# A change to a kernel

A Trainium2 kernel in Tile for eight cores. Each change is traced through the code before it is run; then its result is given, and at the end why.

## The inputs

From the reference program:

~~~python
kernel_name = 'mk_adj_preln_d2_adj_r2_4a18cd'
_drawn_inputs = setup_float32
def setup_float32(seed: int=0):
    np.random.seed(seed)
    _w = jnp.asarray
    def _rec_inputs():
        import jax
        import jax.numpy as jnp
        _gk = jax.random.key(0)
        x = -0.0005207 + 1.001 * jax.random.normal(jax.random.fold_in(_gk, 1), (2048, 256), jnp.float32)
        _w = (1.0 + jnp.arange(2048, dtype=jnp.float32)) ** (-0.5)
        _w = _w / _w.mean()
        _pij = jnp.clip(0.0078125 * _w[:, None] * _w[None, :], 0.0, 1.0)
        _a = jax.random.uniform(jax.random.fold_in(_gk, 2), (2048, 2048)) < _pij
        _af = _a.astype(jnp.float32)
        adj = _af
        return (x, adj)
    x, adj = _rec_inputs()
    def _L0_gnn_setup():
        import jax, jax.numpy as jnp
        import numpy as np
        N = 2048
        INPUT_DIM = 256
        KEY_DIM = 64
        OUT_DIM = 256
        N_HEADS = 8
        IDENTITY_BIAS = 0.01
        MASK_VAL = 1e+16
        def _xavier(key, shape, gain=np.sqrt(2.0)):
            std = gain * np.sqrt(2.0 / (shape[-2] + shape[-1]))
            return jax.random.normal(key, shape, dtype=jnp.float32) * np.float32(std)
        key = jax.random.key(0)
        kx, ka, kk, kq, kv, ko = jax.random.split(key, 6)
        node_matrix = jax.random.normal(kx, (N, INPUT_DIM), dtype=jnp.float32)
        adjacency_matrix = jax.random.bernoulli(ka, 0.01, (N, N)).astype(jnp.float32)
        Wks = _xavier(kk, (N_HEADS, INPUT_DIM, KEY_DIM))
        Wqs = _xavier(kq, (N_HEADS, INPUT_DIM, KEY_DIM))
        Wvs = _xavier(kv, (N_HEADS, INPUT_DIM, KEY_DIM))
        Wo = _xavier(ko, (N_HEADS, KEY_DIM, OUT_DIM))
        return {'node_matrix': node_matrix, 'adjacency_matrix': adjacency_matrix, 'Wks': Wks, 'Wqs': Wqs, 'Wvs': Wvs, 'Wo': Wo}
    _L0_gnn_all = _L0_gnn_setup()
    _L0_gnn_in = {k: v for k, v in _L0_gnn_all.items() if k in ('Wks', 'Wqs', 'Wvs', 'Wo')}
    del _L0_gnn_all
    def _L1_gnn_setup():
        import jax, jax.numpy as jnp
        import numpy as np
        EPS = 1e-08
        key = jax.random.key(0)
        k1, k2, k3, k4 = jax.random.split(key, 4)
        N, IN, OUT = (4096, 256, 256)
        x = jax.random.normal(k1, (N, IN), dtype=jnp.float32)
        adj = jax.random.uniform(k2, (N, N), dtype=jnp.float32)
        W = jax.random.normal(k3, (OUT, IN), dtype=jnp.float32) * (1.0 / np.sqrt(IN))
        b = jax.random.normal(k4, (OUT,), dtype=jnp.float32) * 0.01
        return {'x': x, 'adj': adj, 'W': W, 'b': b}
    _L1_gnn_all = _L1_gnn_setup()
    _L1_gnn_in = {k: v for k, v in _L1_gnn_all.items() if k in ('W', 'b')}
    del _L1_gnn_all
    return {'x': x, 'adj': adj, 'L0_gnn_Wks': _L0_gnn_in['Wks'], 'L0_gnn_Wqs': _L0_gnn_in['Wqs'], 'L0_gnn_Wvs': _L0_gnn_in['Wvs'], 'L0_gnn_Wo': _L0_gnn_in['Wo'], 'L1_gnn_W': _L1_gnn_in['W'], 'L1_gnn_b': _L1_gnn_in['b']}
def setup_float32(seed=0):
    import zlib
    import numpy as np
    out = dict(_drawn_inputs(seed))
    spreads = {}
    factors = {'L1_gnn_b': 8.0}
    for name, (base, spread) in spreads.items():
        noise = np.random.default_rng([zlib.crc32(name.encode()), seed]).standard_normal(out[name].shape)
        drawn = base * np.exp(spread * noise) if base else spread * noise
        out[name] = jnp.asarray(drawn.astype(out[name].dtype))
    for name, factor in factors.items():
        out[name] = (out[name] * factor).astype(out[name].dtype)
    return out
def setup_inputs():
    return {k: jnp.asarray(v).astype(jnp.bfloat16) for k, v in setup_float32(0).items()}
~~~

## The kernel

This version passes the check below.

~~~python
import math
import concourse.bass as bass
from concourse import mybir
from concourse.libnrt import PhysicalAddress, get_dma_mask_from_physical, logical_to_physical_core_id
BF = mybir.dt.bfloat16
F32 = mybir.dt.float32
ACT = mybir.ActivationFunctionType
ALU = mybir.AluOpType
GROUPS = [list(range(8))]
N, D, H, KD = 2048, 256, 8, 64
ROWS = 256
NP = 4
CUT = 160
VW = KD + 1
POOL_MASKS = (5, 7, 10, 12, 15, 17, 20, 22, 24, 27)
VC = 2 * 2 * VW
def input_shard_spec():
    rows = ("core_a", "core_b", "hbm")
    return {"x": (rows, None), "adj": (rows, None)}
def kernel(tc, ins, outs):
    nc = tc.nc
    out = outs[0]
    x_d, adj_d = ins["x"], ins["adj"]
    wk_d, wq_d, wv_d, wo_d = (ins["L0_gnn_" + k] for k in ("Wks", "Wqs", "Wvs", "Wo"))
    w_d, b_d = ins["L1_gnn_W"], ins["L1_gnn_b"]
    pid = nc.vector.partition_id()
    nc.scalar.preload_act_table_set("natural_log_exp_and_others")
    with (
        tc.sbuf_pool(name="const", bufs=1) as cp,
        tc.sbuf_pool(name="work", bufs=3) as wp,
        tc.psum_pool(name="psum", bufs=1) as pp,
    ):
        kr = [[cp.tile([128, 8, ROWS // n], BF, name=f"kr{i}_{j}") for j in range(n)] for i, n in enumerate((2, 1, 1, 1))]
        kr_tiles = [k for ks in kr for k in ks]
        vr = [cp.tile([128, 8, VC], BF, name=f"vr{i}") for i in range(NP)]
        hr = [[(a, b, cp.tile([128, 8, b - a + (0 if a else 2)], BF, name=f"hr{i}_{a}")) for a, b in parts]
              for i, parts in enumerate((((0, D),), ((0, CUT), (CUT, D))))]
        hr_tiles = [part[2] for parts in hr for part in parts]
        recs = cp.tile([128, 2, NP, 2], F32, name="recs")
        ones = cp.tile([128, 1], BF, name="ones")
        half = cp.tile([128, 1], F32, name="half")
        orr = [cp.tile([128, 8, D], BF, name=f"orr{i}") for i in range(2)]
        shared = [*kr_tiles, *vr, *hr_tiles, *orr]
        x_sb = cp.tile([128, 2, 2, D], BF, name="x_sb")
        wl = {nm: cp.tile([128, H, 2 * KD], BF, name="w" + nm) for nm in "kqv"}
        lnd = cp.tile([128, 4], F32, name="lnd")
        wl2 = {nm: cp.tile([128, 2, 2 * KD], BF, name="w2" + nm) for nm in "kq"}
        wr = {nm: [cp.tile([128, 2, n], BF, name=f"r{nm}{n}") for n in (128, 384)] for nm in "kq"}
        adj_sb = [cp.tile([128, N], BF, name=f"adj{t}") for t in range(2)]
        wo_sb = cp.tile([128, NP, 2, D], BF, name="wo_sb")
        wo_mean = cp.tile([128, NP, 1], F32, name="wo_mean")
        ssq = cp.tile([128, 1], F32, name="ssq")
        w_sb = cp.tile([128, 2, D], BF, name="w_sb")
        b_sb = cp.tile([128, D], BF, name="b_sb")
        bias = cp.tile([128, 2, 128], BF, name="bias")
        edges = cp.tile([128, 2, 128], BF, name="edges")
        zeros = cp.tile([128, 128], BF, name="zeros")
        ident = cp.tile([128, 128], BF, name="ident")
        eyeb = cp.tile([128, 128], BF, name="eyeb")
        eps = cp.tile([128, 2], F32, name="eps")
        ks = [cp.tile([128, ROWS], BF, name=f"ks{i}") for i in range(NP)]
        vs = cp.tile([128, NP, 2, 2, VW], BF, name="vs")
        qs = [cp.tile([128, 2, 128], BF, name=f"qs{c}") for c in range(NP)]
        hn = cp.tile([128, 2, D], BF, name="hn")
        hT = [cp.tile([128, 2, 128], BF, name=f"hT{t}") for t in range(2)]
        AT = [cp.tile([128, 16, 128], BF, name=f"AT{t}") for t in range(2)]
        raw = cp.tile([128, 2, 128], BF, name="raw")
        delta = cp.tile([128, 2, 128], BF, name="delta")
        minus = cp.tile([128, 1], BF, name="minus")
        deg = cp.tile([128, 2], F32, name="deg")
        dis = cp.tile([128, 2], F32, name="dis")
        wT = cp.tile([128, 2, D], BF, name="wT")
        xb = cp.tile([128, 2, D], F32, name="xb")
        def load_w(nm, src, eng, h0, h1):
            dst = wl2[nm] if h1 == 2 else wl[nm]
            eng.dma_start(out=dst[:, 0:h1 - h0, :], in_=src[h0:h1, :, :].rearrange("h (p i) k -> p h (i k)", i=2))
        def reorder_w(nm, part, eng):
            src, n = ((wl2[nm], 2), (wl[nm], 6))[part]
            eng.tensor_copy(out=wr[nm][part][:].rearrange("p i (h k) -> p h i k", h=n),
                            in_=src[:, 0:n, :].rearrange("p h (i k) -> p h i k", i=2))
        def load_adj(t):
            nc.sync.dma_start(out=adj_sb[t][:], in_=adj_d[t * 128:(t + 1) * 128, :])
        def hold(t):
            nc.gpsimd.memset(t, 0.0)
        def layernorm_stats(src, name):
            st = wp.tile([128, 6], F32, name="st" + name)
            nc.vector.bn_stats(st[:], src)
            mv = wp.tile([128, 2], F32, name="mv" + name)
            nc.vector.bn_aggr(mv[:], st[:])
            return mv
        def rsqrt(dst, src, eps_ap):
            ln = wp.tile(list(src.shape), F32, name="ln")
            nc.scalar.activation(ln[:], src, ACT.Ln, bias=eps_ap)
            nc.scalar.activation(dst, ln[:], ACT.Exp, scale=-0.5)
        def keys(c, r, kt):
            if len(kr[c]) == 2:
                return kr[c][kt % 2][r, kt // 2, :]
            return kr[c][0][r, kt // 2, (kt % 2) * 128:(kt % 2) * 128 + 128]
        def slow_rows(t, gather):
            bias = wp.tile([128, N], F32, name="slow_bias", bufs=1)
            adjm = wp.tile([128, N], BF, name="slow_adj", bufs=1)
            nc.vector.tensor_copy(out=adjm[:], in_=adj_sb[t][:])
            own = bass.ds(pid * ROWS + t * 128, 128)
            nc.vector.tensor_tensor(out=adjm[:, own], in0=adjm[:, own], in1=ident[:], op=ALU.max)
            nc.vector.tensor_scalar(out=bias[:], in0=adjm[:], scalar1=-1.0, scalar2=1e16, op0=ALU.add, op1=ALU.mult)
            eye = wp.tile([128, 128], F32, name="slow_eye", bufs=1)
            nc.vector.tensor_scalar_mul(out=eye[:], in0=ident[:], scalar1=0.01)
            nc.vector.tensor_tensor(out=bias[:, own], in0=bias[:, own], in1=eye[:], op=ALU.add)
            x1 = pp.tile([128, D], F32, name="slow_x1", tag="tr")
            nc.tensor.matmul(x1[:], ident[:], x_sb[:, t, 0, :], start=True, stop=False)
            for c in range(NP):
                att = wp.tile([128, 2, KD], BF, name="slow_att")
                for hh in range(2):
                    S = wp.tile([128, N], F32, name="slow_s", bufs=1)
                    for j in range(4):
                        ps = pp.tile([128, 512], F32, name="slow_sc", tag="sc", bufs=3)
                        r = slice(hh * 64, hh * 64 + 64)
                        for k in range(4):
                            nc.tensor.matmul(ps[:, k * 128:(k + 1) * 128], qs[c][r, t, :], keys(c, r, 4 * j + k),
                                             start=True, stop=True, tile_position=(hh * 64, 0), skip_group_check=True)
                        cols = slice(512 * j, 512 * j + 512)
                        nc.vector.scalar_tensor_tensor(out=S[:, cols], in0=ps[:], scalar=KD ** -0.5, in1=bias[:, cols],
                                                       op0=ALU.mult, op1=ALU.add)
                    top = wp.tile([128, 1], F32, name="slow_top")
                    nc.vector.tensor_reduce(out=top[:], in_=S[:], axis=mybir.AxisListType.X, op=ALU.max)
                    neg = wp.tile([128, 1], F32, name="slow_neg")
                    nc.vector.tensor_scalar_mul(out=neg[:], in0=top[:], scalar1=-1.0)
                    p = wp.tile([128, N], BF, name="slow_p", bufs=1)
                    nc.scalar.activation(p[:], S[:], ACT.Exp, bias=neg[:])
                    pT = wp.tile([128, 16, 128], BF, name="slow_pt", bufs=1)
                    for g in range(2):
                        tp = pp.tile([128, 8, 128], BF, name="slow_tp", tag="sc", bufs=3)
                        for k in range(8):
                            nc.tensor.transpose(tp[:, k, :], p[:, (8 * g + k) * 128:(8 * g + k + 1) * 128], ident[:])
                        nc.vector.tensor_copy(out=pT[:, 8 * g:8 * g + 8, :], in_=tp[:])
                    a = pp.tile([128, VW], F32, name="slow_av", tag="av")
                    for kt in range(16):
                        o = ((kt % 2) * 2 + hh) * VW
                        nc.tensor.matmul(a[:], pT[:, kt, :], vr[c][:, kt // 2, o:o + VW], start=kt == 0, stop=kt == 15)
                    rec = wp.tile([128, 1], F32, name="slow_rec")
                    nc.vector.reciprocal(rec[:], a[:, KD:VW])
                    nc.vector.tensor_scalar_mul(out=att[:, hh, :], in0=a[:, 0:KD], scalar1=rec[:])
                tp = pp.tile([128, 128], BF, name="slow_atp", tag="sc", bufs=3)
                nc.tensor.transpose(tp[:], att[:].rearrange("p h k -> p (h k)"), ident[:])
                attT = wp.tile([128, 128], BF, name="slow_attT")
                nc.vector.tensor_copy(out=attT[:], in_=tp[:])
                nc.tensor.matmul(x1[:], attT[:], wo_sb[:, c, 0, :], start=False, stop=c == 3)
            mv = layernorm_stats(x1[:], "s")
            ln = wp.tile([128, 1], F32, name="slow_ln")
            nc.scalar.activation(ln[:], mv[:, 1:2], ACT.Ln, bias=eps[:, 0:1])
            sc = wp.tile([128, 1], F32, name="slow_rs")
            nc.scalar.activation(sc[:], ln[:], ACT.Exp, scale=-0.5, bias=lnd[:, 2 + t:3 + t])
            xm = wp.tile([128, D], F32, name="slow_xm")
            nc.vector.tensor_scalar(out=xm[:], in0=x1[:], scalar1=mv[:, 0:1], scalar2=0.0, op0=ALU.subtract, op1=ALU.max)
            nc.vector.tensor_scalar_mul(out=hn[:, t, :], in0=xm[:], scalar1=sc[:])
            tp = pp.tile([128, 2, 128], BF, name="slow_htp", tag="sc", bufs=3)
            for d in range(2):
                nc.tensor.transpose(tp[:, d, :], hn[:, t, d * 128:(d + 1) * 128], ident[:])
            nc.vector.tensor_copy(out=hT[t][:], in_=tp[:])
            hw = pp.tile([128, D], F32, name="slow_hw", tag="sc", bufs=3)
            for d in range(2):
                nc.tensor.matmul(hw[:], hT[t][:, d, :], wT[:, d, :], start=d == 0, stop=d == 1)
            for a, b, dst in hr[t]:
                h1 = wp.tile([128, dst.shape[2]], BF, name=f"slow_h1_{t}{a}", bufs=1)
                nc.vector.memset(h1[:], 0.0)
                nc.vector.tensor_copy(out=h1[:, 0:b - a], in_=hw[:, a:b])
                gather(dst, h1[:])
            nc.vector.tensor_tensor(out=xb[:, t, :], in0=x1[:], in1=b_sb[:], op=ALU.add)
        with (
            tc.collective(replica_groups=GROUPS, shared_outs=[t[:] for t in shared], sems=len(shared)) as cc,
            tc.manual_schedule(),
        ):
            sem = {id(t): s for t, s in zip(shared, cc.sems)}
            def gather(dst, src):
                inc = cc.remote_dma_broadcast_einops(dst[:], src, remote_sem=sem[id(dst)], repeat="R p f -> S p R f")
                cc.wait_inc(sem[id(dst)], inc, acquire=[dst[:]])
            def warm_up(n, src, tag):
                ps = pp.tile([128, 128], F32, name="warm", tag=tag, bufs=3 if tag == "sc" else 1)
                for _ in range(n):
                    nc.tensor.matmul(ps[:], src, src, start=True, stop=True)
            nc.sync.dma_start(out=x_sb[:, :, 0, :], in_=x_d[:, :].rearrange("(t p) d -> p t d", p=128))
            load_w("k", wk_d, nc.scalar, 0, 2)
            load_w("q", wq_d, nc.scalar, 0, 2)
            load_adj(0)
            load_w("k", wk_d, nc.sync, 2, 8)
            load_w("q", wq_d, nc.scalar, 2, 8)
            nc.gpsimd.memset(ones[:], 1.0)
            nc.gpsimd.memset(half[:], -0.5)
            nc.gpsimd.memset(minus[:], -1.0)
            nc.vector.memset(eps[:, 0:1], 1e-5)
            nc.vector.memset(eps[:, 1:2], 1e-8)
            nc.gpsimd.memset(ident[:], 0.0)
            nc.gpsimd.affine_select(out=ident[:], in_=ident[:], compare_op=ALU.not_equal, fill=1.0, base=0,
                                    pattern=[[-1, 128]], channel_multiplier=1)
            nc.vector.memset(zeros[:], 0.0)
            nc.gpsimd.memset(vs[:], 1.0)
            nc.gpsimd.tensor_scalar(out=eyeb[:], in0=ident[:], scalar1=math.exp(0.01), scalar2=0.0, op0=ALU.mult, op1=ALU.add)
            for t in range(2):
                nc.gpsimd.memset(orr[t][:], 0.0)
            mvs = [layernorm_stats(x_sb[:, t, 0, :], f"a{t}") for t in range(2)]
            rss = []
            for t in range(2):
                rs = wp.tile([128, 1], F32, name=f"rs{t}")
                rsqrt(rs[:], mvs[t][:, 1:2], eps[:, 0:1])
                rss.append(rs)
            def normal_rows(t):
                nc.vector.tensor_scalar(out=hn[:, t, :], in0=x_sb[:, t, 0, :], scalar1=mvs[t][:, 0:1], scalar2=rss[t][:],
                                        op0=ALU.subtract, op1=ALU.mult)
            normal_rows(0)
            reorder_w("k", 0, nc.vector)
            normal_rows(1)
            warm_up(30, zeros[:], "sc")
            for t in range(2):
                hp = pp.tile([128, 2, 128], BF, name="hp", tag="sc", bufs=3)
                for i in range(2):
                    nc.tensor.transpose(hp[:, i, :], hn[:, t, i::2], ident[:])
                nc.vector.tensor_scalar_max(out=hT[t][:], in0=hp[:], scalar1=0.0)
            def project_k0(t):
                ps = pp.tile([128, 128], F32, name="pjk0", tag="tr" if t else "av")
                for i in range(2):
                    nc.tensor.matmul(ps[:], wr["k"][0][:, i, :], hT[t][:, i, :], start=i == 0, stop=i == 1)
                nc.scalar.copy(ks[0][:, t * 128:(t + 1) * 128], ps[:])
                gather(kr[0][t], ks[0][:, t * 128:(t + 1) * 128])
            def project(nm, c):
                ps = pp.tile([128, ROWS], F32, name="pj" + nm, tag="av" if nm == "k" or c == 2 else "tr")
                for t in range(2):
                    for i in range(2):
                        nc.tensor.matmul(ps[:, t * 128:(t + 1) * 128], wr[nm][c > 0][:, i, max(c - 1, 0) * 128:max(c, 1) * 128],
                                         hT[t][:, i, :], start=i == 0, stop=i == 1)
                return ps
            def project_k(c, eng):
                ps = project("k", c)
                if eng is nc.scalar:
                    eng.copy(ks[c][:], ps[:])
                else:
                    eng.tensor_copy(out=ks[c][:], in_=ps[:])
            def project_q(c):
                ps = project("q", c)
                nc.vector.tensor_copy(out=qs[c][:], in_=ps[:].rearrange("p (t q) -> p t q", t=2))
            def transpose_adj(t, k0, n, eng, pieces=1):
                ps = pp.tile([128, n, 128], BF, name="tp", tag="tr" if t else "sc", bufs=1 if t else 3)
                for k in range(n):
                    nc.tensor.transpose(ps[:, k, :], adj_sb[t][:, (k0 + k) * 128:(k0 + k + 1) * 128], ident[:])
                m = n // pieces
                for j in range(pieces):
                    dst, src = AT[t][:, k0 + j * m:k0 + (j + 1) * m, :], ps[:, j * m:(j + 1) * m, :]
                    if eng is nc.scalar:
                        eng.copy(dst, src)
                    else:
                        eng.tensor_copy(out=dst, in_=src)
            def diagonal(t):
                return AT[t][:, bass.ds(pid * 2 + t, 1), :]
            def patch_adj(t):
                nc.vector.tensor_copy(out=raw[:, t:t + 1, :], in_=diagonal(t))
                nc.vector.tensor_tensor(out=diagonal(t), in0=raw[:, t:t + 1, :], in1=eyeb[:].unsqueeze(1), op=ALU.max)
            def patch_delta(t):
                nc.vector.tensor_tensor(out=delta[:, t:t + 1, :], in0=diagonal(t), in1=raw[:, t:t + 1, :], op=ALU.subtract)
            def project_v(t, tag):
                ps = pp.tile([128, H, KD], F32, name="vp", tag=tag, bufs=3 if tag == "sc" else 1)
                for i in range(2):
                    nc.tensor.matmul(ps[:], hT[t][:, i, :], wl["v"][:, :, i * KD:(i + 1) * KD],
                                     start=i == 0, stop=i == 1)
                return ps
            def store_v(ps, t, eng):
                dst, src = vs[:, :, t, :, 0:KD], ps[:].rearrange("p (c h) k -> p c h k", c=NP)
                if eng is nc.scalar:
                    eng.copy(dst, src)
                else:
                    eng.tensor_copy(out=dst, in_=src)
            def send_v(c):
                gather(vr[c], vs[:, c, :, :, :].rearrange("p t h w -> p (t h w)"))
            def send_k(c):
                gather(kr[c][0], ks[c][:])
            def count_degrees(t):
                ps = pp.tile([128, 1], F32, name="dg", tag="tr")
                for kt in range(16):
                    nc.tensor.matmul(ps[:], AT[t][:, kt, :], ones[:], start=kt == 0, stop=False)
                nc.tensor.matmul(ps[:], delta[:, t, :], minus[:], start=False, stop=True)
                return ps
            def store_degrees(t, ps):
                nc.vector.tensor_copy(out=deg[:, t:t + 1], in_=ps[:])
            project_k0(0)
            project_k0(1)
            reorder_w("q", 0, nc.vector)
            hold(wl["v"][0:1, 0, 0:1])
            load_w("v", wv_d, nc.sync, 0, 8)
            transpose_adj(0, 0, 8, nc.scalar)
            project_q(0)
            reorder_w("k", 1, nc.vector)
            transpose_adj(0, 8, 8, nc.vector)
            project_k(1, nc.scalar)
            send_k(1)
            patch_adj(0)
            patch_delta(0)
            steps = [(t, c, g) for t in range(2) for c in range(NP) for g in range(4)]
            P, av, atT, wo = {}, {}, {}, {}
            def key_tiles(s):
                t, c, g = steps[s]
                if s < 4:
                    return [2 * (4 * (g % 2) + k) + g // 2 for k in range(4)]
                return [4 * g + k for k in range(4)]
            def pieces(s):
                return [slice(0, 4)] if s < 31 else [slice(0, 2), slice(2, 4)]
            def scores(s):
                t, c, g = steps[s]
                ps = pp.tile([128, 2, 4, 128], F32, name="sc", tag="sc", bufs=3)
                if s == 31:
                    for hh in range(2):
                        nc.tensor.matmul(ps[:, hh, 2:4, :], ident[:], bias[:], start=True, stop=False, skip_group_check=True)
                for k in range(4):
                    kt = key_tiles(s)[k]
                    for hh in range(2):
                        r = slice(hh * 64, hh * 64 + 64)
                        nc.tensor.matmul(ps[:, hh, k, :], keys(c, r, kt), qs[c][r, t, :],
                                         start=s < 31, stop=True, tile_position=(hh * 64, 0), skip_group_check=s == 31)
                p = wp.tile([128, 2, 4, 128], BF, name="p", bufs=12)
                for k in pieces(s):
                    nc.scalar.activation(p[:, :, k], ps[:, :, k], ACT.Exp, scale=KD ** -0.5)
                P[s] = p
            def mask(s):
                t, c, g = steps[s]
                p = P[s]
                k0 = key_tiles(s)[0]
                m = AT[t][:, k0:k0 + 7:2, :] if s < 4 else AT[t][:, k0:k0 + 4, :]
                m = m.unsqueeze(1).broadcast_to([128, 2, 4, 128])
                for k in pieces(s)[:1]:
                    eng = nc.gpsimd if s in POOL_MASKS else nc.vector
                    eng.tensor_tensor(out=p[:, :, k], in0=p[:, :, k], in1=m[:, :, k], op=ALU.mult)
            def values(s):
                t, c, g = steps[s]
                p = P.pop(s)
                if g == 0:
                    av[t, c] = pp.tile([128, 2, VW], F32, name="av", tag="tr" if (t, c) == (1, 3) else "av")
                a = av[t, c]
                for k in range(4):
                    kt = key_tiles(s)[k]
                    for hh in range(2):
                        o = ((kt % 2) * 2 + hh) * VW
                        nc.tensor.matmul(a[:, hh, :], p[:, hh, k, :], vr[c][:, kt // 2, o:o + VW],
                                         start=kt == 0 and hh == 0, stop=kt == 15, skip_group_check=True)
            def reciprocals(t, c):
                nc.vector.reciprocal(recs[:, t, c, :].unsqueeze(2), av[t, c][:, :, KD:VW])
            def scale_att(t, c, eng):
                a = av.pop((t, c))
                rec = recs[:, t, c, :]
                att = wp.tile([128, 2, KD], BF, name="att")
                if eng is nc.scalar:
                    for hh in range(2):
                        eng.activation(att[:, hh, :], a[:, hh, 0:KD], ACT.Copy, scale=rec[:, hh:hh + 1])
                else:
                    eng.tensor_tensor(out=att[:], in0=a[:, :, 0:KD], in1=rec.unsqueeze(2).broadcast_to([128, 2, KD]), op=ALU.mult)
                atT[t, c] = att
            def normalise(t, c):
                reciprocals(t, c)
                scale_att(t, c, nc.vector)
            def transpose_att(t, c, eng=nc.vector):
                if (t, c) == (1, 2):
                    tp = tails[1][:, 1, 0:128]
                else:
                    tp = pp.tile([128, 128], BF, name="atp", tag="tr")[:]
                nc.tensor.transpose(tp, atT[t, c][:].rearrange("p h k -> p (h k)"), ident[:])
                atT[t, c] = tp
                if eng is not None:
                    copy_att(t, c, eng)
            def copy_att(t, c, eng):
                tp = atT[t, c]
                attT = wp.tile([128, 128], BF, name="attT", bufs=5)
                if eng is nc.scalar:
                    eng.copy(attT[:], tp)
                else:
                    eng.tensor_copy(out=attT[:], in_=tp)
                atT[t, c] = attT
            def project_out(t, cs, part=0):
                if t not in wo:
                    wo[t] = pp.tile([128, t + 1, D], F32, name="wo", tag="av" if t else "tr")
                if t == 1 and cs[0] == 0:
                    nc.tensor.matmul(wo[t][:, part, :], ident[:], x_sb[:, t, part, :], start=part == 1, stop=False, skip_group_check=True)
                for c in cs:
                    nc.tensor.matmul(wo[t][:, part, :], atT[t, c][:], wo_sb[:, c, part, :], start=t == 0 and c == 0, stop=c == 3,
                                     skip_group_check=True)
            xT, row = {}, {}
            def project_out_transposed(t, cs):
                if t not in xT:
                    xT[t] = tails[0][:].rearrange("p (d q) -> p d q", d=2)
                    for d in range(2):
                        nc.tensor.matmul(xT[t][:, d, :], x_sb[:, t, 1, d * 128:(d + 1) * 128], ident[:], start=d == 0, stop=False,
                                         skip_group_check=True)
                for c in cs:
                    for d in range(2):
                        nc.tensor.matmul(xT[t][:, d, :], wo_sb[:, c, 1, d * 128:(d + 1) * 128], atT[t, c][:], start=False, stop=c == 3,
                                         skip_group_check=True)
            def relu_first():
                xm = wp.tile([128, D], BF, name="xm0")
                nc.gpsimd.tensor_scalar(out=xm[:], in0=wo[0][:], scalar1=row[0][:, 0:1], scalar2=0.0, op0=ALU.subtract, op1=ALU.max)
                xT[0] = xm
            def transpose_first():
                ps = tails[1][:, 0, 0:256].rearrange("p (d q) -> p d q", d=2)
                for d in range(2):
                    nc.tensor.transpose(ps[:, d, :], xT[0][:, d * 128:(d + 1) * 128], ident[:])
                xm = wp.tile([128, 2, 128], BF, name="xm")
                nc.scalar.copy(xm[:], ps)
                xT[0] = xm
            def relu_rows(t):
                xm = wp.tile([128, 2, 128], BF, name="xm")
                for d in range(2):
                    nc.vector.tensor_scalar_max(out=xm[:, d, :], in0=xT[t][:, d, :], scalar1=0.0)
                xT[t] = xm
            def project_rows(t):
                hw = pp.tile([128, D], F32, name="hw", tag="sc", bufs=3)[:] if t else tails[2][:]
                nc.tensor.matmul(hw, xT[t][:, 0, :], wT[:, 0, :], start=True, stop=False, skip_group_check=True)
                for a, b, _ in hr[t]:
                    nc.tensor.matmul(hw[:, a:b], xT[t][:, 1, :], wT[:, 1, a:b], start=False, stop=True, skip_group_check=True)
                xT[t] = hw
            def keep_rows():
                x1 = cp.tile([128, D], F32, name="x1")
                nc.vector.tensor_tensor(out=x1[:], in0=wo[0][:, 0, :], in1=x_sb[:, 0, 0, :], op=ALU.add)
                wo[0] = x1
            def row_stats(t):
                row[t] = layernorm_stats(wo[t][:], "b")
            def row_scale(t):
                sc = wp.tile([128, 1], F32, name="sc1")
                if t == 0:
                    mv = row[0]
                    ve = wp.tile([128, 1], F32, name="ve")
                    nc.gpsimd.tensor_tensor(out=ve[:], in0=mv[:, 1:2], in1=eps[:, 0:1], op=ALU.add)
                    nc.gpsimd.tensor_tensor(out=ve[:], in0=ve[:], in1=half[:], op=ALU.pow)
                    nc.gpsimd.tensor_tensor(out=sc[:], in0=ve[:], in1=dis[:, 0:1], op=ALU.mult)
                else:
                    sq = wp.tile([128, D], F32, name="sq")
                    nc.scalar.activation(sq[:], wo[1][:, 1, :], ACT.Square, accum_out=ssq[:])
                    ln = wp.tile([128, 1], F32, name="lnv")
                    nc.scalar.activation(ln[:], ssq[:], ACT.Ln, bias=eps[:, 0:1], scale=1.0 / D)
                    nc.scalar.activation(sc[:], ln[:], ACT.Exp, scale=-0.5, bias=lnd[:, 2 + t:3 + t])
                row[t] = sc
            cnts = {}
            def row_counts(t):
                h1 = [wp.tile([128, dst.shape[2]], BF, name=f"h1_{t}{a}", bufs=1) for a, _, dst in hr[t]]
                w = hr[t][0][1]
                nc.vector.memset(h1[0][:, w + 1:w + 2], 0.0)
                low = wp.tile([128, 8], F32, name="low")
                rec = recs[:, t, :, :].rearrange("p c h -> p (c h)")
                nc.vector.tensor_scalar(out=low[:], in0=rec, scalar1=1e20, scalar2=None, op0=ALU.is_lt)
                good = wp.tile([128, 8], F32, name="good")
                nc.vector.scalar_tensor_tensor(out=good[:], in0=rec, scalar=1e-30, in1=low[:], op0=ALU.is_gt, op1=ALU.mult,
                                               accum_out=h1[0][:, w:w + 1])
                cnts[t] = h1
            def row_send(t):
                sc = row[t]
                for (a, b, dst), h1 in zip(hr[t], cnts[t]):
                    if a:
                        nc.vector.tensor_scalar_mul(out=h1[:, 0:b - a], in0=xT[t][:, a:b], scalar1=sc[:])
                    else:
                        nc.scalar.activation(h1[:, 0:b], xT[t][:, 0:b], ACT.Copy, scale=sc[:])
                for (a, b, dst), h1 in zip(hr[t], cnts[t]):
                    gather(dst, h1[:])
            def restore(t):
                nc.vector.tensor_copy(out=diagonal(t), in_=raw[:, t:t + 1, :])
            def add_bias():
                nc.gpsimd.tensor_tensor(out=xb[:, 0, :], in0=wo[0][:], in1=b_sb[:], op=ALU.add)
                nc.vector.tensor_tensor(out=xb[:, 1, :], in0=wo[1][:, 0, :], in1=b_sb[:], op=ALU.add)
            def degree_scale(t):
                nc.gpsimd.tensor_tensor(out=lnd[:, t:t + 1], in0=deg[:, t:t + 1], in1=eps[:, 1:2], op=ALU.add)
                nc.gpsimd.tensor_tensor(out=dis[:, t:t + 1], in0=lnd[:, t:t + 1], in1=half[:], op=ALU.pow)
            def log_scales():
                nc.scalar.activation(lnd[:, 2:4], dis[:], ACT.Ln)
            G = {}
            def spread(kh, it, Rs):
                if it not in G:
                    halves = ((0, CUT, "sc"), (CUT, D, "sc" if it else "tr"))
                    G[it] = [(a, b, pp.tile([128, b - a], F32, name="gps", tag=tag, bufs=3 if tag == "sc" else 1))
                             for a, b, tag in halves]
                for a, b, ps in G[it]:
                    for ha, hb, src in hr[kh]:
                        lo, hi = max(a, ha), min(b, hb)
                        for R in Rs if lo < hi else ():
                            nc.tensor.matmul(ps[:, lo - a:hi - a], AT[it][:, 2 * R + kh, :], src[:, R, lo - ha:hi - ha],
                                             start=kh == 0 and R == 0, stop=kh == 1 and R == 7, skip_group_check=True)
            def transpose_w():
                ps = pp.tile([128, 2, D], BF, name="wtp", tag="tr")
                for o in range(2):
                    for d in range(2):
                        nc.tensor.transpose(ps[:, d, o * 128:(o + 1) * 128], w_sb[:, o, d * 128:(d + 1) * 128], ident[:])
                nc.vector.tensor_copy(out=wT[:], in_=ps[:])
            def centre_x():
                nc.vector.tensor_scalar(out=x_sb[:, 1, 1, :], in0=x_sb[:, 1, 0, :], scalar1=mvs[1][:, 0:1], scalar2=None,
                                        op0=ALU.subtract)
            def mean_wo(c):
                nc.vector.tensor_reduce(out=wo_mean[:, c, :], in_=wo_sb[:, c, 0, :], axis=mybir.AxisListType.X, op=ALU.add)
            def scale_mean():
                nc.vector.tensor_scalar(out=wo_mean[:], in0=wo_mean[:], scalar1=1.0 / D, scalar2=None, op0=ALU.mult)
            def centre_wo(cs):
                for c in cs:
                    nc.vector.tensor_scalar(out=wo_sb[:, c, 1, :], in0=wo_sb[:, c, 0, :], scalar1=wo_mean[:, c, :], scalar2=None,
                                            op0=ALU.subtract)
            extra = {}
            def at(s, *fns):
                extra.setdefault(s, []).extend(fns)
            def late_loads():
                hold(wo_sb[0:1, 0, 0, 0:1])
                nc.sync.dma_start(out=wo_sb[:, :, 0, :], in_=wo_d[:, :, :].rearrange("(c h2) k o -> (h2 k) c o", h2=2))
                hold(w_sb[0:1, 0, 0:1])
                nc.sync.dma_start(out=w_sb[:], in_=w_d[:, :].rearrange("(t p) d -> p t d", p=128))
                hold(b_sb[0:1, 0:1])
                nc.sync.dma_start(out=b_sb[:], in_=b_d[:].unsqueeze(0).broadcast_to([128, D]))
            def project_values():
                for t in range(2):
                    store_v(project_v(t, "tr"), t, nc.vector)
            def late_adj():
                hold(adj_sb[1][0:1, 0:1])
                load_adj(1)
            at(0, lambda: reorder_w("q", 1, nc.vector), lambda: project_k(2, nc.vector), lambda: send_k(2))
            at(1, lambda: project_q(1))
            at(2, project_values, lambda: send_v(0), late_adj, lambda: project_k(3, nc.vector), lambda: send_v(1), lambda: send_k(3),
               lambda: send_v(2), lambda: send_v(3), late_loads)
            at(9, centre_x)
            for c in range(NP):
                at(18 + c, lambda c=c: mean_wo(c))
            at(17, transpose_w)
            at(21, scale_mean, lambda: last_degrees())
            at(22, lambda: centre_wo([0, 1]))
            at(24, lambda: centre_wo([2, 3]))
            at(4, lambda: project_q(2))
            at(5, lambda: store_degrees(0, count_degrees(0)))
            at(6, lambda: project_q(3))
            for j in range(4):
                at((11, 12, 14, 15)[j], lambda j=j: transpose_adj(1, 4 * j, 4, nc.vector))
            def patch_second():
                patch_adj(1)
            def last_degrees():
                store_degrees(1, count_degrees(1))
            def when(s):
                n = s + (7 if s < 4 else 6 if s < 24 else 5 if s < 26 else 4 if s < 28 else 3 if s < 31 else 2)
                return n + 1 if s % 4 == 0 and 0 < s < 28 else n + (s == 28)
            at(17, lambda: degree_scale(0))
            order = {}
            for s in range(32):
                order.setdefault(when(s), []).append(s)
            order_done = {v for n, vs in order.items() if n < 31 for v in vs}
            for t in range(2):
                for c in range(NP):
                    e = when(16 * t + 4 * c + 3)
                    if t == 1 and c >= 2:
                        continue
                    extra.setdefault(e, []).insert(0, lambda t=t, c=c: normalise(t, c))
                    if (t, c) != (1, 1):
                        at(e + 2, lambda t=t, c=c: transpose_att(t, c))
                    if c == 3:
                        at(e + 3, lambda: project_out(0, [0, 1, 2, 3]))
                        at(e + 3, lambda: row_counts(0))
                        at(e + 4, keep_rows)
                        at(e + 7, lambda: row_stats(0))
            at(16, patch_second)
            def bias_edges():
                nc.vector.tensor_scalar(out=edges[:], in0=AT[1][:, 14:16, :], scalar1=1.0, scalar2=-1.0, op0=ALU.min, op1=ALU.add)
            def bias_diagonal():
                nc.vector.tensor_scalar(out=bias[:], in0=AT[1][:, 14:16, :], scalar1=1.0, scalar2=0.01 * KD ** 0.5, op0=ALU.is_gt, op1=ALU.mult)
            def bias_sum():
                nc.vector.scalar_tensor_tensor(out=bias[:], in0=edges[:], scalar=1e16, in1=bias[:], op0=ALU.mult, op1=ALU.add)
            at(19, bias_edges)
            at(20, bias_diagonal)
            at(23, bias_sum)
            at(20, lambda: patch_delta(1))
            for s in range(31):
                scores(s)
                if s == 30:
                    scores(31)
                    transpose_att(1, 1, None)
                for v in order.get(s, ()):
                    values(v)
                for f in extra.get(s, ()):
                    f()
                if s >= 2:
                    mask(s - 2)
            tails = [pp.tile([128, D], F32, name="tail0", tag="sc", bufs=3), pp.tile([128, 2, 1024], BF, name="tail1", tag="sc", bufs=3),
                     pp.tile([128, D], F32, name="tail2", tag="sc", bufs=3)]
            relu_first()
            row_scale(0)
            degree_scale(1)
            mask(29)
            copy_att(1, 1, nc.vector)
            for v in range(24, 28):
                if v not in order_done:
                    values(v)
            mask(30)
            mask(31)
            reciprocals(1, 2)
            scale_att(1, 2, nc.vector)
            values(28)
            values(29)
            transpose_first()
            values(30)
            project_out_transposed(1, [])
            values(31)
            project_rows(0)
            reciprocals(1, 3)
            scale_att(1, 3, nc.vector)
            transpose_att(1, 2, nc.vector)
            row_send(0)
            log_scales()
            project_out(1, [0, 1], 1)
            transpose_att(1, 3)
            restore(0)
            restore(1)
            project_out_transposed(1, [0, 1, 2])
            project_out(1, [2, 3], 1)
            project_out_transposed(1, [3])
            relu_rows(1)
            row_counts(1)
            row_scale(1)
            project_rows(1)
            project_out(1, [0, 1, 2, 3])
            row_send(1)
            add_bias()
            spread(0, 0, range(8))
            spread(0, 1, range(4))
            def finish(t, sums, send):
                ob = wp.tile([128, D], BF, name="ob")
                for a, b, ps in sums:
                    nc.vector.scalar_tensor_tensor(out=ob[:, a:b], in0=ps[:], scalar=dis[:, t:t + 1], in1=xb[:, t, a:b],
                                                   op0=ALU.mult, op1=ALU.add)
                send(orr[t], ob[:])
            def send_to_rank0(pairs):
                for arm in tc.SwitchCoreId([mybir.EngineType.Pool]):
                    rank = arm.logical % 8
                    to = logical_to_physical_core_id(arm.logical - rank, arm.node_id_4, trn_type="TRN2")
                    pa = PhysicalAddress.from_phys(to, node_id=arm.node_id_4)
                    mask = get_dma_mask_from_physical(arm.pa.phys, to)
                    for dst, src in pairs:
                        cc.remote_dma(dst[:, rank, :], src, remote_sem=sem[id(dst)], pid=pa.pnc, routing_id=pa.rid, dma_engine_mask=mask)
                    if rank == 0:
                        total = 0
                        for r in range(8):
                            ph = logical_to_physical_core_id(arm.logical + r, arm.node_id_4, trn_type="TRN2")
                            total += get_dma_mask_from_physical(ph, to).bit_count()
                        for dst, _ in pairs:
                            cc.wait_inc(sem[id(dst)], total, acquire=[dst[:]])
            def store(t, eng):
                eng.dma_start(out=out[:, :].rearrange("(r t p) d -> t p r d", t=2, p=128)[t], in_=orr[t][:])
            pairs = []
            for t in range(2):
                if t == 1:
                    spread(0, 1, range(4, 8))
                spread(1, t, range(8))
                finish(t, G[t], lambda dst, src: pairs.append((dst, src)))
            send_to_rank0(pairs)
            for t in range(2):
                store(t, nc.sync)
            cnt = pp.tile([128, 8], F32, name="cnt", tag="tr")
            for t in range(2):
                nc.tensor.matmul(cnt[0:1, :], ones[:], hr[t][0][2][:, :, hr[t][0][1]], start=t == 0, stop=t == 1)
            total = wp.tile([1, 1], F32, name="total")
            nc.vector.tensor_reduce(out=total[:], in_=cnt[0:1, :], axis=mybir.AxisListType.X, op=ALU.add)
            bad = wp.tile([1, 1], mybir.dt.int32, name="bad")
            nc.vector.tensor_scalar(out=bad[:], in0=total[:], scalar1=8.0 * N - 0.5, scalar2=None, op0=ALU.is_lt)
        ET = mybir.EngineType
        flag = nc.values_load(bad[0:1, 0:1], engines=(ET.PE, ET.DVE, ET.Activation, ET.Pool, ET.SP), min_val=0, max_val=1)
        with tc.If(flag != 0, preferred_fallthrough_block=False):
            with tc.collective(replica_groups=GROUPS, shared_outs=[t[:] for t in (*hr_tiles, *orr)], sems=len(hr_tiles) + 2) as cc:
                sem = {id(t): q for t, q in zip((*hr_tiles, *orr), cc.sems)}
                def gather(dst, src):
                    inc = cc.remote_dma_broadcast_einops(dst[:], src, remote_sem=sem[id(dst)], repeat="R p f -> S p R f")
                    cc.wait_inc(sem[id(dst)], inc, acquire=[dst[:]])
                for t in range(2):
                    slow_rows(t, gather)
                for it in range(2):
                    gs = pp.tile([128, D], F32, name="gps", tag="sc", bufs=3)
                    for kt in range(16):
                        for a, b, src in hr[kt % 2]:
                            nc.tensor.matmul(gs[:, a:b], AT[it][:, kt, :], src[:, kt // 2, 0:b - a],
                                             start=kt == 0, stop=kt == 15, skip_group_check=True)
                    finish(it, [(0, D, gs)], gather)
                    store(it, nc.scalar)
~~~

## The check

Each version is built for the chip and then run in the instruction-level simulator with its race detector on. The run must end, and the outputs must be finite and agree with the reference within bounds. A version can fail by a data race, a semaphore race, a deadlock, NaN or inf, wrong values, a read of memory that it has not written, or a refusal by the build. The simulator fills memory that was never written with NaN and refuses most reads of bytes that still belong to an earlier tile. Tile gives a tile its slot at its first write; tiles of one tag take their slots in the order in which the code first writes them, while other ready work may be reordered; a deadlock over slots is found when the kernel is built. The race detector takes semaphore waits and drains, with what follows from them, as order. Queue order serves between TensorE's matmuls and transposes, except in the row-tile case below; on another engine it does not order a compute instruction's write after an earlier compute instruction's read, whatever the distance. It also counts as data races, when nothing orders them, two engines on one PSUM bank and 32-partition quadrant, reads included; two matmuls from different row tiles of one tiling mode into one bank and quadrant; and two Pool instructions in which different Q7 cores both read or both write the same 16 partitions, the cores being counted from each operand's start partition. A wait on an engine's compute instruction covers its earlier compute instructions. Most reads of SBUF or PSUM bytes last written under another tensor's name are refused, padding included.

## Change 1, to the kernel above

~~~diff
--- before.py
+++ after.py
@@ -288,10 +288,6 @@
             project_q(0)
             reorder_w("k", 1, nc.vector)
             transpose_adj(0, 8, 8, nc.vector)
-            project_k(1, nc.scalar)
-            send_k(1)
-            patch_adj(0)
-            patch_delta(0)
             steps = [(t, c, g) for t in range(2) for c in range(NP) for g in range(4)]
             P, av, atT, wo = {}, {}, {}, {}
             def key_tiles(s):
@@ -503,18 +499,18 @@
                 hold(b_sb[0:1, 0:1])
                 nc.sync.dma_start(out=b_sb[:], in_=b_d[:].unsqueeze(0).broadcast_to([128, D]))
             def project_values():
+                vp = [project_v(t, ("tr", "av")[t]) for t in range(2)]
                 for t in range(2):
-                    store_v(project_v(t, "tr"), t, nc.vector)
+                    store_v(vp[t], t, nc.vector)
             def late_adj():
                 hold(adj_sb[1][0:1, 0:1])
                 load_adj(1)
-            at(0, lambda: reorder_w("q", 1, nc.vector), lambda: project_k(2, nc.vector), lambda: send_k(2))
+            at(0, lambda: project_k(1, nc.vector), lambda: send_k(1), lambda: reorder_w("q", 1, nc.vector),
+               lambda: project_k(2, nc.vector), lambda: send_k(2))
             at(1, lambda: project_q(1))
-            at(2, project_values, lambda: send_v(0), late_adj, lambda: project_k(3, nc.vector), lambda: send_v(1), lambda: send_k(3),
-               lambda: send_v(2), lambda: send_v(3), late_loads)
-            at(9, centre_x)
-            for c in range(NP):
-                at(18 + c, lambda c=c: mean_wo(c))
+            at(2, lambda: patch_adj(0))
+            at(3, project_values, lambda: send_v(0), lambda: project_k(3, nc.vector), lambda: send_k(3), lambda: send_v(1),
+               late_adj, lambda: send_v(2), lambda: send_v(3), late_loads, lambda: patch_delta(0))
             at(17, transpose_w)
             at(21, scale_mean, lambda: last_degrees())
             at(22, lambda: centre_wo([0, 1]))
@@ -522,8 +518,11 @@
             at(4, lambda: project_q(2))
             at(5, lambda: store_degrees(0, count_degrees(0)))
             at(6, lambda: project_q(3))
+            at(9, centre_x)
+            for c in range(NP):
+                at(18 + c, lambda c=c: mean_wo(c))
             for j in range(4):
-                at((11, 12, 14, 15)[j], lambda j=j: transpose_adj(1, 4 * j, 4, nc.vector))
+                at((13, 14, 15, 16)[j], lambda j=j: transpose_adj(1, 4 * j, 4, nc.vector))
             def patch_second():
                 patch_adj(1)
             def last_degrees():
@@ -549,7 +548,7 @@
                         at(e + 3, lambda: row_counts(0))
                         at(e + 4, keep_rows)
                         at(e + 7, lambda: row_stats(0))
-            at(16, patch_second)
+            at(17, patch_second)
             def bias_edges():
                 nc.vector.tensor_scalar(out=edges[:], in0=AT[1][:, 14:16, :], scalar1=1.0, scalar2=-1.0, op0=ALU.min, op1=ALU.add)
             def bias_diagonal():
~~~

### Trace

1. Hunks in order.
 - Before `steps`: `project_k(1, nc.scalar)`, `send_k(1)`, `patch_adj(0)` and `patch_delta(0)` are removed. They touch tag "av", `ks[1]`, `kr[1]` and its semaphore, `raw`, `AT[0]` and `delta`.
 - `project_values`: both `project_v` calls now precede the stores, on tags "tr" and "av".
 - `at(0)` gains K projection 1 (now copied by Vector) and its send. `at(2)` becomes `patch_adj(0)`. `at(3)` holds the V work, K projection 3, the sends, `late_adj`, `late_loads` and `patch_delta(0)`.
 - `at(9, centre_x)` and the loop `at(18 + c, mean_wo(c))` move below the `at(21)`, `at(22)`, `at(24)`, `at(4)`, `at(5)` and `at(6)` registrations. They touch `x_sb` and `wo_mean`.
 - `transpose_adj(1, ...)` moves from steps 11, 12, 14, 15 to 13, 14, 15, 16 (tag "tr", `AT[1]`).
 - `patch_second` moves from 16 to 17.

2. Is `kr[1]` ready for its readers? Step 4 is (t=0, c=1), so `scores(4)` reads `keys(1, ...)`. `send_k(1)` is issued in step 0's extras, with its `cc.wait_inc(..., acquire=[dst[:]])`. `qs[1]` comes from `project_q(1)` at 1, after `reorder_w("q", 1, ...)` at 0. `wr["k"][1]` is written by `reorder_w("k", 1, nc.vector)`, which still precedes the loop. The moved send keeps its own wait, so none is lost.

3. Can the move form a cycle? TensorE now reaches `scores(0)` before projection 1. `scores(0)` needs only `kr[0]` and `qs[0]`, both produced earlier by every core, and nothing in `kr[0]` depends on `ks[1]`. Tag "av" has one slot: projection 1 is copied out by Vector, then projection 2 takes the slot, and Vector's queue holds those copies in the same order. No wait points backwards.

4. Does the mask see the patched diagonal? Each trip runs `scores(s)`, the values, the extras, and then `mask(s - 2)`. At s=2 the extra `patch_adj(0)` comes before `mask(0)`, the first reader of `AT[0]` by a mask. `patch_delta(0)` at 3 reads the diagonal and `raw[:, 0:1]`, both already written. `count_degrees(0)` at 5 reads `delta[:, 0]`, after step 3. This order holds.

5. PSUM at step 3. `project_v(0, "tr")` is [128, 8, 64] F32, 2048 bytes, one bank. `project_v(1, "av")` is the same size, and "av" already holds a 2048-byte `wo` later. Six banks for "sc" plus one each makes 8. The previous "tr" tile is `project_q(1)`, copied by Vector at step 1; the previous "av" tile is `project_k(2)`, copied at step 0. Then `project_k(3)` needs "av" after `store_v(vp[1], ...)`, which Vector issues before the projection 3 copy. Next come `project_q(2)` on "av" at 4, and `values(0)` at `when(0)` = 7 opens `av[0, 0]`. No slot is requested while its release lies behind the requester.

6. V and K arrivals: `values(0)` at 7 reads `vr[0]`, sent at 3. `scores(12)` reads `kr[3]`, sent at 3, and `qs[3]` from step 6. `adj_sb[1]` is loaded from step 3 (the hold is on Pool, the load on Sync) and first read at step 13.

7. Is `AT[1]` complete in time? The transposes fill k-tiles 0-3, 4-7, 8-11 and 12-15 at 13 to 16. `patch_second` follows at 17, and `mask(16)` comes at s=18. `bias_edges` reads tiles 14:16 at 19, `patch_delta(1)` is at 20 and `last_degrees` at 21. For "tr", `transpose_att(0, 0)` lands at 12, `transpose_att(0, 1)` at 15 after that step's `transpose_adj`, and `transpose_w` at 17; Vector copies each out in turn. The dates are consistent.

8. The moved `mean_wo` loop: does registration order matter? `at` does `extra.setdefault(s, []).extend(fns)`, so calls for one step run in the order registered, apart from `normalise`, which is inserted at 0. For c = 0, 1, 2 the steps are 18, 19, 20: `wo_mean[:, 0..2, :]` are written before 21. For c = 3 the step is 21, shared with `at(21, scale_mean, lambda: last_degrees())`.

9. Previously the loop was registered above `at(21, ...)`, giving `mean_wo(3)` and then `scale_mean`. Now `at(21, scale_mean, ...)` is registered first. At 21 the list is `normalise(0, 3)` (`when(15)` = 21, inserted at the head), `scale_mean`, `last_degrees`, `mean_wo(3)`.

10. What does `scale_mean` read? `in0=wo_mean[:]` covers all four columns. Who has written column 3 by then? The only writers of `wo_mean` are `mean_wo(c)` and `scale_mean` itself; no memset covers it. So on partitions 0-127, four bytes of column 3 are read before any write. Both instructions are on Vector and the dependency tracking follows the order of the code, so `mean_wo(3)` is ordered after `scale_mean`, as a write after a read. No schedule rescues it.

11. Consequence if the read were tolerated: the NaN fill times 1/256 goes to column 3, then `mean_wo(3)` replaces it with the raw sum of 256 columns. `centre_wo([2, 3])` at 24 would then subtract 256 times the mean from `wo_sb[:, 3, 0, :]`. That spoils the row-tile-1 variance and its second layer. The unwritten read comes first, though.

12. `centre_x` at 9 is still alone at its step with respect to its data: `x_sb[:, 1, 1, :]` is first used in the tails. This move is harmless.

13. Weighing: the K, V, patch and transpose moves all close. The one fault is certain on every schedule: `scale_mean` at step 21 reads column 3 of `wo_mean` before `mean_wo(3)` writes it. The NaN produced on the way and the wrong centring afterwards follow from that same read. The forecast is a failure by a read of memory never written.

Verdict before the run: it reads memory that it has not written, or goes out of bounds (chance of passing: 3 in 100).

### Result

The version read memory that it had not written, or went out of bounds.

~~~text
concourse.bass_interp.WorkerFailure: Worker process crashed during simulation: 1 (exit code 1), 2 (exit code 1), 3 (exit code 1), 4 (exit code 1), 5 (exit code 1), 6 (exit code 1), 7 (exit code 1), 8 (exit code 1)
Worker 1 raised RuntimeError: Attempt to read data for sbuf tensor wo_mean_137 (id: 37) accessed memory that's partially uninitialized
(The other workers' errors are in this exception's `raised`, and on stderr.)
~~~

## Trying a fix

Steps 8 to 10 of the trace found this fault: the message's `wo_mean_137` is the tile `wo_mean`, whose column 3 `scale_mean` reads at step 21 before `mean_wo(3)`. A repair can register the `mean_wo` loop above the `at(21, scale_mean, ...)` line again; `centre_x` may stay where it is.

~~~diff
--- before.py
+++ after.py
@@ -512,4 +512,6 @@
             at(3, project_values, lambda: send_v(0), lambda: project_k(3, nc.vector), lambda: send_k(3), lambda: send_v(1),
                late_adj, lambda: send_v(2), lambda: send_v(3), late_loads, lambda: patch_delta(0))
+            for c in range(NP):
+                at(18 + c, lambda c=c: mean_wo(c))
             at(17, transpose_w)
             at(21, scale_mean, lambda: last_degrees())
@@ -520,6 +522,4 @@
             at(6, lambda: project_q(3))
             at(9, centre_x)
-            for c in range(NP):
-                at(18 + c, lambda c=c: mean_wo(c))
             for j in range(4):
                 at((13, 14, 15, 16)[j], lambda j=j: transpose_adj(1, 4 * j, 4, nc.vector))
~~~

With the loop registered first, step 21 runs `mean_wo(3)` and then `scale_mean`, so all four columns are written before they are read, and `centre_wo` gets true means. The patch adds no tile and no wait. The remaining risk is a second fault that the crash hid, in the delayed key and value sends, the PSUM tags "tr" and "av", or the later adjacency transposes. The build already passed, which speaks against a slot deadlock, so a pass is likely. Chance of passing: 88 in 100.

The patched version passed the check.

The pass confirms that the column was left unwritten by registration order alone. The patch cures the fault: it puts `mean_wo(3)` back before `scale_mean` and gives up only the loop's new place in the text. `centre_x` and the K, V, patch and transpose moves stay. Moving the `at(21, scale_mean, ...)` line below the loop would serve as well. The patched version was not run on a chip.

## Why change 1 failed

The deciding rule comes from the code: `at` appends with `extend`, and the main loop runs a step's list in that order. Tile then keeps the order of the code for these two instructions, which both access `wo_mean`. Before the change, the loop stood above the `at(21, ...)` line, and nothing else protected `scale_mean`.

A chip would be harmed by the code's own order (not run): column 3 would end as the raw sum, never multiplied by `1.0 / D`, and `centre_wo([2, 3])` would, for c = 3, subtract 256 times the mean.

The trace in hindsight. The forecast was right. Steps 8 to 10 decided it, and they hold. Step 11's wrong centring follows from the same order and was not run. The patched version keeps the moved K, V, patch and transpose work, so its pass bears out, for the simulator, the conclusion of steps 2 to 7 that those moves bring no failure.

To carry over. When registrations into per-step lists are moved, list each step number that two registrations share and check that the producer is still appended before the consumer; here the last trip of a loop, `18 + 3`, met `at(21, scale_mean, ...)`.
